# Tensor engine warm-up at the start of the state-space phase: what triggers it, how many filler matmuls it issues, and filler after the first transpose

A Trainium2 kernel in raw Bass, reviewed for correctness before it was run.

## The reference

~~~python
import numpy as np
import jax
import jax.numpy as jnp
def _softmax(x, axis=-1):
    return jax.nn.softmax(x, axis=axis)
def _gelu(x):
    return jax.nn.gelu(x, approximate=True)
def _silu(x):
    return jax.nn.silu(x)
def _sigmoid(x):
    return jax.nn.sigmoid(x)
def _layernorm(x, axis=-1, eps=1e-05):
    m = jnp.mean(x, axis=axis, keepdims=True)
    v = jnp.var(x, axis=axis, keepdims=True)
    return (x - m) / jnp.sqrt(v + eps)
def _scatter_add(tgt, idx, src, axis=0):
    return tgt.at[idx].add(src)
def _segment_sum(src, seg, n):
    return jax.ops.segment_sum(src, seg, n)
kernel_name = 'mk_macaron_d1_jaxref_r8_5de910'
def setup_inputs(seed: int=0):
    np.random.seed(seed)
    _w = jnp.asarray
    def _L0_attn_setup():
        import jax, jax.numpy as jnp
        import numpy as np
        BATCH, SEQ, D_MODEL, STATE_DIM = (8, 256, 128, 128)
        def _cayley_circulant_eigenvalues(a_params, n):
            half_n = n // 2
            a_full = jnp.zeros((n,), dtype=a_params.dtype)
            a_full = a_full.at[1:half_n].set(a_params[:half_n - 1])
            a_full = a_full.at[half_n + 1:].set(-a_params[:half_n - 1][::-1])
            omega = jnp.fft.fft(a_full).imag
            w2 = omega * omega
            denom = 1.0 + w2
            return ((1.0 - w2) / denom + 1j * (-2.0 * omega / denom)).astype(jnp.complex64)
        key = jax.random.key(seed)
        k1, k2, k3, k4 = jax.random.split(key, 4)
        u = jax.random.normal(k1, (BATCH, SEQ, D_MODEL), dtype=jnp.float32)
        a_params = jax.random.normal(k2, (STATE_DIM // 2,), dtype=jnp.float32) * 0.1
        B_w = jax.random.normal(k3, (STATE_DIM, D_MODEL), dtype=jnp.float32) / np.sqrt(D_MODEL).astype(np.float32)
        C_w = jax.random.normal(k4, (D_MODEL, STATE_DIM), dtype=jnp.float32) / np.sqrt(STATE_DIM).astype(np.float32)
        D = jnp.zeros((D_MODEL,), dtype=jnp.float32)
        return {'u': u, 'a_params': a_params, 'B_w': B_w, 'C_w': C_w, 'D': D}
    _L0_attn_in = _L0_attn_setup()
    def _L0_ffn_setup():
        import jax, jax.numpy as jnp
        import numpy as np
        B, S, D = (4, 256, 128)
        E = 8
        F = 512
        T = B * S
        CAP = 160
        key = jax.random.key(seed)
        k1, k2, k3, k4 = jax.random.split(key, 4)
        inputs = jax.random.normal(k1, (B, S, D), dtype=jnp.float32)
        gate_w = jax.random.normal(k2, (D, E), dtype=jnp.float32) / np.sqrt(D)
        w1 = jax.random.normal(k3, (E, D, F), dtype=jnp.float32) / np.sqrt(D)
        w2 = jax.random.normal(k4, (E, F, D), dtype=jnp.float32) / np.sqrt(F)
        return {'inputs': inputs, 'gate_w': gate_w, 'w1': w1, 'w2': w2}
    _L0_ffn_in = _L0_ffn_setup()
    _d = {'L0_attn_u': _L0_attn_in['u'], 'L0_attn_a_params': _L0_attn_in['a_params'], 'L0_attn_B_w': _L0_attn_in['B_w'], 'L0_attn_C_w': _L0_attn_in['C_w'], 'L0_attn_D': _L0_attn_in['D'], 'L0_ffn_gate_w': _L0_ffn_in['gate_w'], 'L0_ffn_w1': _L0_ffn_in['w1'], 'L0_ffn_w2': _L0_ffn_in['w2']}
    _x0 = _d['L0_attn_u']
    _d['L0_attn_u'] = jax.random.normal(jax.random.fold_in(jax.random.key(seed), 1), (8, 512, 128), dtype=_x0.dtype)
    del _x0
    return _d
def reference(L0_attn_u, L0_attn_a_params, L0_attn_B_w, L0_attn_C_w, L0_attn_D, L0_ffn_gate_w, L0_ffn_w1, L0_ffn_w2):
    def _L0_attn_ref(u, a_params, B_w, C_w, D):
        import jax, jax.numpy as jnp
        import numpy as np
        BATCH, SEQ, D_MODEL, STATE_DIM = (8, 256, 128, 128)
        def _cayley_circulant_eigenvalues(a_params, n):
            half_n = n // 2
            a_full = jnp.zeros((n,), dtype=a_params.dtype)
            a_full = a_full.at[1:half_n].set(a_params[:half_n - 1])
            a_full = a_full.at[half_n + 1:].set(-a_params[:half_n - 1][::-1])
            omega = jnp.fft.fft(a_full).imag
            w2 = omega * omega
            denom = 1.0 + w2
            return ((1.0 - w2) / denom + 1j * (-2.0 * omega / denom)).astype(jnp.complex64)
        n = B_w.shape[0]
        lambdas = _cayley_circulant_eigenvalues(a_params, n)
        Bu = jnp.einsum('bsd,nd->bsn', u, B_w)
        def step(h, bu_t):
            Wh = jnp.fft.ifft(lambdas * jnp.fft.fft(h.astype(jnp.float32))).real.astype(h.dtype)
            h_new = Wh + bu_t
            return (h_new, h_new)
        h0 = jnp.zeros((u.shape[0], n), dtype=u.dtype)
        _, hs = jax.lax.scan(step, h0, jnp.swapaxes(Bu, 0, 1))
        y = jnp.einsum('sbn,dn->bsd', hs, C_w) + D * u
        return y
    def _L0_ffn_ref(inputs, gate_w, w1, w2):
        import jax, jax.numpy as jnp
        import numpy as np
        B, S, D = (4, 256, 128)
        E = 8
        F = 512
        T = B * S
        CAP = 160
        tokens = inputs.reshape(-1, D)
        logits = tokens @ gate_w
        probs = jax.nn.softmax(logits, axis=-1)
        expert_idx = jnp.argmax(probs, axis=-1)
        mask1 = jax.nn.one_hot(expert_idx, E, dtype=tokens.dtype)
        pos = (jnp.cumsum(mask1, axis=0) - 1.0).astype(jnp.int32)
        sec_mask = mask1[:, :, None] * jax.nn.one_hot(pos, CAP, dtype=tokens.dtype)
        combine_weights = probs[:, :, None] * sec_mask
        expert_input = jnp.einsum('tec,td->ecd', sec_mask, tokens)
        h = jax.nn.relu(jnp.einsum('ecd,edf->ecf', expert_input, w1))
        expert_output = jnp.einsum('ecf,efd->ecd', h, w2)
        out = jnp.einsum('tec,ecd->td', combine_weights, expert_output)
        return out.reshape(inputs.shape)
    x = L0_attn_u
    x = x + 0.5 * _L0_ffn_ref(_layernorm(x, axis=-1), L0_ffn_gate_w, L0_ffn_w1, L0_ffn_w2)
    x = x + _L0_attn_ref(_layernorm(x, axis=-1), L0_attn_a_params, L0_attn_B_w, L0_attn_C_w, L0_attn_D)
    x = x + 0.5 * _L0_ffn_ref(_layernorm(x, axis=-1), L0_ffn_gate_w, L0_ffn_w1, L0_ffn_w2)
    return x
_drawn_inputs = setup_inputs
def setup_inputs(seed=0):
    import zlib
    import numpy as np
    out = dict(_drawn_inputs(seed))
    spreads = {'L0_attn_D': (0.0, 0.8)}
    factors = {}
    for name, (base, spread) in spreads.items():
        noise = np.random.default_rng([zlib.crc32(name.encode()), seed]).standard_normal(out[name].shape)
        drawn = base * np.exp(spread * noise) if base else spread * noise
        out[name] = jnp.asarray(drawn.astype(out[name].dtype))
    for name, factor in factors.items():
        out[name] = (out[name] * factor).astype(out[name].dtype)
    return out
~~~

## The kernel before

This version passed the check below.

Parts that the change does not touch are left out, as marked.

~~~python
import concourse.bass as bass
from concourse import mybir
from contextlib import ExitStack
def macaron_moe_ssm_kernel(nc, x_in, x_turned, a_params, b_w, c_w_turned, d_skip, gate_w, w1, w2, const_center, const_early, const_late, out):
    F32, F16, BF16, I16, I32, U32 = (mybir.dt.float32, mybir.dt.float16, mybir.dt.bfloat16, mybir.dt.int16,
                                     mybir.dt.int32, mybir.dt.uint32)
    ALU, ACT, AX = mybir.AluOpType, mybir.ActivationFunctionType, mybir.AxisListType.X
    NB, SEQ, D = x_in.shape
    E, _, F = w1.shape
    P = 128
    T = NB * SEQ
    TB = SEQ // P
    NT = T // P
    CAP = 160
    SLOTS = E * CAP
    NS = SLOTS // P
    FC = F // P
    HC = FC // 2
    Q = 32
    SW = 64
    NSTRIP = SLOTS // SW
    PIECES = [[(0, NB)], [(0, 3), (3, 6), (6, NB)]]
    TURNED = [(0, 4), (4, NB - 1)]
    HALF = NT // 2
    WARM_START, WARM_SLOTS, WARM_SSM = 5, 9, 8
    SKIP = 2.0 * T
    EPS = 1e-5
    ctx = ExitStack()
    with ctx:
        def sb(name, shape, dt=F32):
            return ctx.enter_context(nc.sbuf_tensor(name, shape, dt))
        def sem(name):
            return ctx.enter_context(nc.semaphore(name))
        bank = [ctx.enter_context(nc.psum_tensor(f"bank{i}", [P, 512], F32)) for i in range(8)]
        center = sb("center", [P, P])
        ce = sb("ce", [P, const_early.shape[1]])
        cl = sb("cl", [P, const_late.shape[1]])
        at = [0]
        def part(n):
            at[0] += n
            return ce[:, at[0] - n:at[0]]
        ident, sines = part(P), part(P)
        tri_less_one, rev, iota_place, iota_strip, token_code = part(P), part(E), part(SW), part(NSTRIP), part(NT)
        basis_in, basis_out, basis_turned = cl[:, 0:2 * P], cl[:, 2 * P:3 * P], cl[:, 3 * P:4 * P]
        tri_bf = sb("tri_bf", [P, P], BF16)
        rev_bf = sb("rev_bf", [P, E], BF16)
        token_half = sb("token_half", [P, NT], F16)
        strip_no = sb("strip_no", [P, NSTRIP, NT], I16)
        place_no = sb("place_no", [P, SW, NT], I16)
        warm_in = sb("warm_in", [P, SEQ], BF16)
        ones_bf = sb("ones_bf", [P, P], BF16)
        restart = [[sb(f"restart{n}_{k}", [P, E, (b1 - b0) * TB], BF16) for k, (b0, b1) in enumerate(PIECES[n])]
                   for n in range(2)]
        eps = sb("eps", [P, 1])
        par = sb("par", [P // 2, 1])
        bw = sb("bw", [P, D])
        cwT = sb("cwT", [P, D])
        dsk = sb("dsk", [P, D])
        gate = sb("gate", [P, E])
        gate_c = sb("gate_c", [P, Q])
        w1s = sb("w1s", [P, E, F])
        w2s = sb("w2s", [P, E, FC, D])
        xt = sb("xt", [P, T])
        x1 = sb("x1", [P, NT, D])
        x2 = sb("x2", [P, NT, D])
        xT = sb("xT", [P, 2, SEQ])
        lgT = sb("lgT", [P, 2, SEQ])
        top = sb("top", [P, NT])
        is_top = sb("is_top", [P, NT, E], BF16)
        key = sb("key", [P, NT, E], BF16)
        top_key = sb("top_key", [P, NT])
        chosen = [[sb(f"chosen{n}_{k}", [P, E, (b1 - b0) * TB], BF16) for k, (b0, b1) in enumerate(PIECES[n])]
                  for n in range(2)]
        counted = [[sb(f"counted{n}_{k}", [P, E, (b1 - b0) * TB], BF16) for k, (b0, b1) in enumerate(PIECES[n])]
                   for n in range(2)]
        own_count = sb("own_count", [P, E, NT])
        count = sb("count", [P, NT])
        over = sb("over", [P, NT])
        slot_f = sb("slot_f", [P, NT])
        slot_i = sb("slot_i", [P, NT], I16)
        split_i = sb("split_i", [P, 2, NT], I16)
        hot_place = sb("hot_place", [P, SW, NT], F16)
        hot_strip = sb("hot_strip", [P, NSTRIP, NT], F16)
        hot_tok = sb("hot_tok", [P, NSTRIP, NT], F16)
        unfilled = sb("unfilled", [SW, NSTRIP])
        below = sb("below", [SW, NSTRIP])
        tok_low = sb("tok_low", [SW, NSTRIP])
        tok_high = sb("tok_high", [SW, NSTRIP])
        tok = sb("tok", [P, NS], U32)
        xg = sb("xg", [P, NS, D])
        xc = sb("xc", [P, NS, D])
        xcT = sb("xcT", [P, SLOTS])
        gstat = sb("gstat", [P, NS, 6])
        gmv = sb("gmv", [P, NS, 2])
        gsd = sb("gsd", [P, NS])
        table_load = sb("table_load", [P, 2])
        grs = sb("grs", [P, NS])
        lg = sb("lg", [P, NS, E])
        lgx = sb("lgx", [P, NS])
        pe_ = sb("prob_e", [P, NS, E])
        psm = sb("prob_sum", [P, NS])
        prc = sb("prob_rc", [P, NS])
        gscale = sb("gscale", [P, NS])
        hT = sb("hT", [P, 2, FC, CAP])
        eoT = sb("eoT", [P, SLOTS])
        xnew = sb("xnew", [P, NS, D])
        om = sb("om", [P, 4])
        ct = sb("ct", [P, SEQ + 1])
        st = sb("st", [P, SEQ + 1])
        tmp = sb("tmp", [P, 2, SEQ // 2])
        bt = sb("bt", [P, 2 * P])
        g1 = sb("g1", [P, D])
        g2 = sb("g2", [P, D])
        sstat = sb("sstat", [P, 2, TB, 6])
        smv = sb("smv", [P, 2, TB, 2])
        ssd = sb("ssd", [P, 2, TB])
        srs = sb("srs", [P, 2, TB])
        snb = sb("snb", [P, 2, TB])
        u = sb("u", [P, 2, TB, D])
        ud = sb("ud", [P, TB, D])
        w = sb("w", [P, 2, TB, D])
        uT = sb("uT", [P, 2, SEQ])
        vq = sb("vq", [P, SEQ])
        va = sb("va", [P, SEQ])
        vb = sb("vb", [P, SEQ])
        z = sb("z", [P, SEQ])
        zc = sb("zc", [P, 2, SEQ])
        zs = sb("zs", [P, 2, SEQ])
        x1_dram = nc.dram_tensor("x1_scratch", [T, D], F32, kind="Internal").ap()
        x_rows = x_in.rearrange("b s d -> (b s) d")
        out_rows = out.rearrange("b s d -> (b s) d")
        def tiles(rows, b):
            return rows[b * SEQ:(b + 1) * SEQ, :].rearrange("(c p) d -> p c d", p=P)
        warm_set, eps_set, place_set, d_center = sem("warm_set"), sem("eps_set"), sem("place_set"), sem("d_center")
        d_early, d_late, d_gate, d_par, d_bw, d_cw, d_dsk = (sem(f"d_{n}") for n in
                                                             ("early", "late", "gate", "par", "bw", "cw", "dsk"))
        d_w1 = [sem(f"d_w1_{i}") for i in range(2)]
        d_w2 = [sem(f"d_w2_{i}") for i in range(2)]
        d_xt = [sem(f"d_xt{b}") for b in range(NB)]
        d_x1 = [sem(f"d_x1_{b}") for b in range(NB)]
        d_fill = sem("d_fill")
        d_gather = [sem(f"d_gather{j}") for j in range(NS)]
        d_scatter = sem("d_scatter")
        d_out = sem("d_out")
        pool_set, pool_chain, dve_chain = sem("pool_set"), sem("pool_chain"), sem("dve_chain")
        set_ps, set_sb = sem("set_ps"), sem("set_sb")
        gate_ps, gate_sb, omega_ps, tables = sem("gate_ps"), sem("gate_sb"), sem("omega_ps"), sem("tables")
        xT_ps, xT_sb, logits = sem("xT_ps"), sem("xT_sb"), sem("logits")
        lgT_ps, lgT_sb = sem("lgT_ps"), sem("lgT_sb")
        def piece(n, k):
            return n * len(PIECES[0]) + k
        def hot_parts(n, k):
            t0, t1 = (b * TB for b in PIECES[n][k])
            return [(t0, (t0 + t1) // 2), ((t0 + t1) // 2, t1)] if n == 0 else [(t0, t1)]
        marked, ranked, rank_read, hot, placed, indexed = (sem(n) for n in ("marked", "ranked", "rank_read", "hot",
                                                                            "placed", "indexed"))
        centered, slotT_ps, slotT_sb, slot_logits = (sem(n) for n in ("centered", "slotT_ps", "slotT_sb", "slot_logits"))
        gvar, gsd_r, lg_r, pe_r = (sem(n) for n in ("gvar", "gsd_r", "lg_r", "pe_r"))
        h_ps, h_sb, eo_ps, eo_sb, row_ps, row_sb = (sem(n) for n in ("h_ps", "h_sb", "eo_ps", "eo_sb", "row_ps", "row_sb"))
        svar, ssd_r, snb_r, u_r, ud_r, w_r = (sem(n) for n in ("svar", "ssd_r", "snb_r", "u_r", "ud_r", "w_r"))
        uT_ps, uT_sb, v_ps, vq_sb, va_r, vb_r, z_r = (sem(n) for n in ("uT_ps", "uT_sb", "v_ps", "vq_sb", "va_r", "vb_r", "z_r"))
        zc_r, zs_r, y_ps, x2_r = (sem(n) for n in ("zc_r", "zs_r", "y_ps", "x2_r"))
        def experts_before(j):
            return -(-(j + 1) * P // CAP)
        def tiles_before(e):
            return -(-(e + 1) * CAP // P)
        pe_steps = [(s[0], int(s[1])) for s in
                    "i0 x1 i1 x2 u0 i2 u1 i3 d0 i4 l0 l1 i5 d1 l2 i6 u2 l3 i7 i8 d2 i9 u3 l4 l5 l6 l7 l8 l9 u4 d3 o0 o1 u5 d4".split()]
        dve_steps = [(s[0], int(s[1])) for s in "i0 i1 i2 i3 i4 i5 d0 i6 i7 d1 i8 i9 d2 p7 l0 f0 d3".split()]
        pe_steps += [(s[0], int(s[1])) for s in "o2 o3 u6 d5 o4 o5 u7 d6 o6 o7 d7 o8 o9".split()]
        dve_steps += [(s[0], int(s[1])) for s in "o0 o1 d4 o2 p8 o3 d5 o4 o5 d6 o6 o7 d7 o8 o9".split()]
        act_steps = [(s[0], int(s[1])) for s in
                     "i0 i1 u0 i2 u1 i3 i4 i5 i6 u2 i7 i8 g0 i9 u3 u4 e0 u5 u6 u7".split()]
        block = ctx.enter_context(nc.Block())
        @block.sync
        def _(sp):
            sp.dma_start(center[:, :], const_center).then_inc(d_center, 16)
            for b in range(NB):
                sp.dma_start(xt[:, b * SEQ:(b + 1) * SEQ], x_turned[:, b * SEQ:(b + 1) * SEQ]).then_inc(d_xt[b], 16)
            sp.dma_start(bw[:, :], b_w).then_inc(d_bw, 16)
            sp.dma_start(cwT[:, :], c_w_turned).then_inc(d_cw, 16)
            sp.dma_start(cl[:, :], const_late).then_inc(d_late, 16)
            for i in range(2):
                h = slice(i * E // 2, (i + 1) * E // 2)
                sp.dma_start(w1s[:, h, :], w1[h].rearrange("e d f -> d e f")).then_inc(d_w1[i], 16)
                for e in range(i * E // 2, (i + 1) * E // 2):
                    sp.dma_start(w2s[:, e, :, :], w2[e].rearrange("(c p) d -> p c d", p=P)).then_inc(d_w2[i], 16)
            sp.dma_start(dsk[:, :], d_skip.partition_broadcast(P)).then_inc(d_dsk, 16)
            sp.wait_ge(d_gather[NS - 1], 16)
            sp.dma_start(x1_dram, x_rows).then_inc(d_fill, 16)
            sp.wait_ge(d_fill, 16)
            sp.wait_ge(d_scatter, 16 * NS)
            for b in range(NB):
                sp.dma_start(x1[:, b * TB:(b + 1) * TB, :], tiles(x1_dram, b)).then_inc(d_x1[b], 16)
            for b in range(NB):
                sp.wait_ge(x2_r, b + 1)
                sp.dma_start(tiles(out_rows, b), x2[:, b * TB:(b + 1) * TB, :]).then_inc(d_out, 16)
            sp.wait_ge(d_out, 16 * NB)
            sp.wait_ge(d_scatter, 16 * NS * 2)
        @block.gpsimd
        def _(pool):
            links = [0]
            def link(ins):
                links[0] += 1
                ins.then_inc(pool_chain, 1)
                pool.wait_ge(pool_chain, links[0])
            nc.gpsimd.memset(ones_bf[:, :], 1.0)
            nc.gpsimd.memset(warm_in[:, :], 1.0).then_inc(warm_set, 1)
            nc.gpsimd.memset(eps[:, :], EPS).then_inc(eps_set, 1)
            for n in range(2):
                for mask in restart[n]:
                    link(nc.gpsimd.memset(mask[:, :, :], 1.0))
                    nc.gpsimd.memset(mask[:, :, 0:1], 0.0)
            pool.wait_ge(d_early, 16)
            nc.gpsimd.tensor_copy(rev_bf[:, :], rev)
            nc.gpsimd.tensor_copy(tri_bf[:, :], tri_less_one).then_inc(pool_set, 1)
            nc.gpsimd.tensor_copy(strip_no[:, :, :], iota_strip.unsqueeze(2).broadcast_to([P, NSTRIP, NT]))
            nc.gpsimd.tensor_copy(token_half[:, :], token_code).then_inc(pool_set, 1)
            nc.gpsimd.memset(xg[:, :, :], 0.0).then_inc(pool_set, 1)
            def gather(n):
                pool.wait_ge(indexed, n + 1)
                pool.wait_ge(pool_set, 3)
                if n == 1:
                    pool.wait_ge(d_out, 16 * NB)
                    pool.wait_ge(row_sb, NS)
# ... lines 226 to 229 left out
            def scatter(n):
                if n == 0:
                    pool.wait_ge(d_fill, 16)
                for j in range(NS):
                    pool.wait_ge(row_sb, n * NS + j + 1)
                    pool.indirect_dma_start((x1_dram, out_rows)[n],
                                            bass.IndirectOffsetOnAxis(ap=tok[:, j:j + 1], axis=0),
                                            xnew[:, j, :], None,
                                            bounds_check=T - 1, oob_is_err=False).then_inc(d_scatter, 16)
            gather(0)
            scatter(0)
# ... lines 241 to 356 left out
        def _(dve):
# ... lines 358 to 362 left out
            V = nc.vector
# ... lines 364 to 452 left out
            def index(n):
# ... lines 454 to 459 left out
                if n == 1:
                    dve.wait_ge(d_scatter, 16 * NS)
                for r in range(P // SW):
                    ins = V.scalar_tensor_tensor(tok[r * SW:(r + 1) * SW, :], tok_high[:, r::P // SW], float(HALF * P),
# ... lines 464 to 514 left out
            def stats(b):
                dve.wait_ge(d_x1[b], 16)
                for c in range(TB):
                    ins = V.bn_stats(sstat[:, b % 2, c, :], x1[:, b * TB + c, :])
# ... lines 519 to 526 left out
                dve.wait_ge(ssd_r, b + 1)
                if b >= 2:
                    dve.wait_ge(u_r, b - 1)
                link(V.reciprocal(srs[:, b % 2, :], ssd[:, b % 2, :]))
                V.scalar_tensor_tensor(snb[:, b % 2, :], smv[:, b % 2, :, 0], -1.0, srs[:, b % 2, :],
                                       ALU.mult, ALU.mult).then_inc(snb_r, 1)
            def add_back(b):
                dve.wait_ge(y_ps, b + 1)
                dve.wait_ge(w_r, b + 1)
                V.tensor_tensor(x2[:, b * TB:(b + 1) * TB, :], bank[6][:, :].rearrange("p (c d) -> p c d", c=TB),
                                w[:, b % 2, :, :], ALU.add).then_inc(x2_r, 1)
            for i in range(-2, NB + 1):
                if 0 <= i < NB:
                    dve.wait_ge(v_ps, i + 1)
                    V.tensor_tensor(va[:, :], bank[4][:, :], ct[:, 0:SEQ], ALU.mult).then_inc(va_r, 1)
                if i + 2 < NB:
                    stats(i + 2)
                if i >= 1:
                    add_back(i - 1)
                if i + 2 < NB:
                    shift(i + 2)
                if 0 <= i < NB:
                    dve.wait_ge(va_r, i + 1)
                    dve.wait_ge(vb_r, i + 1)
                    if i >= 1:
                        dve.wait_ge(zs_r, i)
                    V.tensor_tensor_scan(z[:, :], va[:, :], vb[:, :], 0.0, ALU.add, ALU.add).then_inc(z_r, 1)
                    dve.wait_ge(z_r, i + 1)
                    if i >= 2:
                        dve.wait_ge(y_ps, i - 1)
                    V.tensor_tensor(zc[:, i % 2, :], z[:, :], ct[:, 0:SEQ], ALU.mult).then_inc(zc_r, 1)
                for k, (_, b1) in enumerate(PIECES[1][:-1]):
                    if i == b1 + 1:
                        mark(1, k)
                    if i == b1 + 2:
                        make_hot(1, k)
            mark(1, len(PIECES[1]) - 1)
            make_hot(1, len(PIECES[1]) - 1)
            index(1)
            slots(1)
        @block.tensor
        def _(pe):
            M = nc.tensor.matmul
            def keep_warm(n):
                for _ in range(n):
                    M(bank[4][:, :], ones_bf[:, :], warm_in[:, :], start=True, stop=True)
            pe.wait_ge(warm_set, 1)
            keep_warm(WARM_START)
            pe.wait_ge(d_center, 16)
            pe.wait_ge(d_gate, 16)
            M(bank[5][:, 0:E], center[:, :], gate[:, :], start=True, stop=True).then_inc(gate_ps, 1)
            keep_warm(1)
            pe.wait_ge(gate_sb, 1)
            def omega():
                pe.wait_ge(d_early, 16)
                pe.wait_ge(d_par, 16)
                M(bank[5][:, E:E + 1], sines[0:P // 2, :], par[:, :], start=True, stop=True).then_inc(omega_ps, 1)
            def turn_x2(b):
                pe.wait_ge(x2_r, b + 1)
                if b >= 1:
                    pe.wait_ge(xT_sb, b)
                for c in range(TB):
                    ins = nc.tensor.transpose(bank[1][:, c * P:(c + 1) * P], x2[:, b * TB + c, :], ident)
                ins.then_inc(xT_ps, 1)
            def gate_turned(k):
                for j, b in enumerate(range(*TURNED[k])):
                    pe.wait_ge(d_xt[b], 16)
                    ins = M(bank[2 + k][j * Q:(j + 1) * Q, :], gate_c[:, :], xt[:, b * SEQ:(b + 1) * SEQ],
                            start=True, stop=True)
                    if b + 1 < TURNED[k][1]:
                        keep_warm(2)
                ins.then_inc(lgT_ps, 1)
                keep_warm(2)
            def turn_logits(k):
                rows = (TURNED[k][1] - TURNED[k][0]) * Q
                pe.wait_ge(lgT_sb, k + 1)
                for c in range(TB):
                    ins = nc.tensor.transpose(bank[2 + k][:, c * rows:(c + 1) * rows],
                                              lgT[0:rows, k, c * P:(c + 1) * P], ident[0:rows, 0:rows])
                ins.then_inc(logits, 1)
            def gate_last():
                pe.wait_ge(d_xt[NB - 1], 16)
                for c in range(TB):
                    t = (NB - 1) * TB + c
                    ins = M(bank[1][:, c * E:(c + 1) * E], xt[:, t * P:(t + 1) * P], gate_c[:, 0:E],
                            start=True, stop=True)
                ins.then_inc(logits, 1)
            def gate_x2(b):
                k = [b0 <= b < b1 for b0, b1 in PIECES[1]].index(True)
                pe.wait_ge(xT_sb, b + 1)
                if k >= 2 and b == PIECES[1][k][0]:
                    pe.wait_ge(rank_read, piece(1, k - 2) + 1)
                for c in range(TB):
                    t = (b - PIECES[1][k][0]) * TB + c
                    ins = M(bank[2 + k % 2][:, t * E:(t + 1) * E], xT[:, b % 2, c * P:(c + 1) * P], gate_c[:, 0:E],
                            start=True, stop=True)
                ins.then_inc(logits, 1)
            def rank(n, k):
                wd = (PIECES[n][k][1] - PIECES[n][k][0]) * TB
                pe.wait_ge(marked, piece(n, k) + 1)
                q = bank[2 + k % 2][:, 0:wd * E].rearrange("p (e t) -> p e t", e=E)
                for before in range(k):
                    last = (PIECES[n][before][1] - PIECES[n][before][0]) * TB - 1
                    M(q, ones_bf[:, :], counted[n][before][:, :, last:last + 1].broadcast_to([P, E, wd]),
                      start=(before == 0), stop=False)
                M(q, ones_bf[:, :], counted[n][k][:, :, :], start=(k == 0), stop=False)
                M(q, tri_bf[:, :], chosen[n][k][:, :, :], start=False, stop=True).then_inc(ranked, 1)
            def place(n, k):
                for part_no, (t0, t1) in enumerate(hot_parts(n, k)):
                    pe.wait_ge(hot, sum(len(hot_parts(m, j)) for m, j in ((0, 0), (1, 0), (1, 1), (1, 2)) if (m, j) < (n, k))
                               + part_no + 1)
                    for t in range(t0, t1):
                        ins = M(bank[7][0:SW, 0:NSTRIP], hot_place[:, :, t], hot_tok[:, :, t],
                                start=(t == 0), stop=(t == NT - 1))
                if k == len(PIECES[n]) - 1:
                    ins.then_inc(placed, 1)
            def slots(n):
                for kind, i in pe_steps:
                    if kind == "x":
                        keep_warm(i)
                    elif kind == "i":
                        pe.wait_ge(centered, n * NS + i + 1)
                        if i >= 2:
                            pe.wait_ge(slotT_sb, n * NS + i - 1)
                        nc.tensor.transpose(bank[i % 2][:, 0:P], xc[:, i, :], ident)\
                            .then_inc(slotT_ps, 1)
                    elif kind == "l":
                        pe.wait_ge(slotT_sb, n * NS + i + 1)
                        pe.wait_ge(indexed, n + 1)
                        ins = M(bank[2][:, i * E:(i + 1) * E], xcT[:, i * P:(i + 1) * P], gate[:, :], start=True, stop=True)
                        if i == NS - 1:
                            ins.then_inc(slot_logits, 1)
                    elif kind == "u":
                        if n == 0 and i % (E // 2) == 0:
                            pe.wait_ge(d_w1[i // (E // 2)], 16)
                        pe.wait_ge(slotT_sb, n * NS + tiles_before(i))
                        for half in range(2):
                            if i >= 1:
                                pe.wait_ge(h_sb, n * 2 * E + 2 * (i - 1) + half + 1)
                            for c in range(HC):
                                ch = half * HC + c
                                ins = M(bank[4 + half][:, c * CAP:(c + 1) * CAP],
                                        w1s[:, i, ch * P:(ch + 1) * P], xcT[:, i * CAP:(i + 1) * CAP],
                                        start=True, stop=True)
                            ins.then_inc(h_ps, 1)
                    elif kind == "d":
                        if n == 0 and i % (E // 2) == 0:
                            pe.wait_ge(d_w2[i // (E // 2)], 16 * (E // 2))
                        pe.wait_ge(h_sb, n * 2 * E + 2 * i + 2)
                        if i >= 2:
                            pe.wait_ge(eo_sb, n * E + i - 1)
                        for c in range(FC):
                            ins = M(bank[6 + i % 2][:, 0:CAP], w2s[:, i, c, :], hT[:, i % 2, c, :],
                                    start=(c == 0), stop=(c == FC - 1))
                        ins.then_inc(eo_ps, 1)
                    else:
                        pe.wait_ge(eo_sb, n * E + min(E, experts_before(i)))
                        if i == 0:
                            pe.wait_ge(lg_r, n + 1)
                        if i >= 2:
                            pe.wait_ge(row_sb, n * NS + i - 1)
                        nc.tensor.transpose(bank[2 + i % 2][:, 0:P], eoT[:, i * P:(i + 1) * P], ident)\
                            .then_inc(row_ps, 1)
            gate_turned(0)
            omega()
            turn_logits(0)
            gate_turned(1)
            turn_logits(1)
            gate_last()
            pe.wait_ge(d_late, 16)
            pe.wait_ge(d_bw, 16)
            pe.wait_ge(d_cw, 16)
            M(bank[6][:, 0:2 * P], bw[:, :], basis_in, start=True, stop=True)
            M(bank[4][:, 0:P], basis_out, cwT[:, :], start=True, stop=True)
            M(bank[4][:, P:2 * P], basis_turned, cwT[:, :], start=True, stop=True).then_inc(set_ps, 1)
            pe.wait_ge(pool_set, 1)
            rank(0, 0)
            pe.wait_ge(tables, 1)
            keep_warm(16)
            place(0, 0)
            keep_warm(24)
            slots(0)
            def turn_u(b):
                pe.wait_ge(u_r, b + 1)
                if b >= 1:
                    pe.wait_ge(uT_sb, b)
                for c in range(TB):
                    ins = nc.tensor.transpose(bank[0][:, c * P:(c + 1) * P], u[:, b % 2, c, :], ident)
                ins.then_inc(uT_ps, 1)
            def read_out(b):
                pe.wait_ge(zc_r, b + 1)
                pe.wait_ge(zs_r, b + 1)
                if b >= 1:
                    pe.wait_ge(x2_r, b)
                for c in range(TB):
                    cs = slice(c * P, (c + 1) * P)
                    M(bank[6][:, cs], zc[:, b % 2, cs], g1[:, :], start=True, stop=False)
                    ins = M(bank[6][:, cs], zs[:, b % 2, cs], g2[:, :], start=False, stop=True)
                ins.then_inc(y_ps, 1)
            pe.wait_ge(row_sb, NS)
            pe.wait_ge(d_x1[0], 16)
            keep_warm(WARM_SSM)
            turn_u(0)
            for i in range(NB + 2):
                if i < NB:
                    pe.wait_ge(uT_sb, i + 1)
                    if i >= 1:
                        pe.wait_ge(va_r, i)
                        pe.wait_ge(vq_sb, i)
                    M(bank[4][:, :], bt[:, 0:P], uT[:, i % 2, :], start=True, stop=True)
                    M(bank[5][:, :], bt[:, P:2 * P], uT[:, i % 2, :], start=True, stop=True).then_inc(v_ps, 1)
                if i - 2 == NB - 2:
                    gate_x2(i - 2)
                if 0 <= i - 1 < NB:
                    read_out(i - 1)
                if i + 1 < NB:
                    turn_u(i + 1)
                for k, (_, b1) in enumerate(PIECES[1][:-1]):
                    if i == b1 + 2:
                        rank(1, k)
                    if i == b1 + 3 and b1 + 3 <= NB:
                        place(1, k)
                if 0 <= i - 2 < NB - 2 or i - 2 == NB - 1:
                    gate_x2(i - 2)
                if 0 <= i - 1 < NB:
                    turn_x2(i - 1)
            for k, (_, b1) in enumerate(PIECES[1][:-1]):
                if b1 + 3 > NB:
                    place(1, k)
            rank(1, len(PIECES[1]) - 1)
            place(1, len(PIECES[1]) - 1)
            pe.wait_ge(indexed, 2)
            keep_warm(WARM_SLOTS)
            slots(1)
def shape_constants(np, P, E, SW, NSTRIP, NT):
    n = np.arange(P)
    eye = np.eye(P)
    k = np.arange(P) % (P // 2)
    rows = np.arange(1, P + 1)
    sines = -2.0 * np.sin(2 * np.pi * ((rows[:, None] * k[None, :]) % P) / P)
    sines[P // 2 - 1:, :] = 0.0
    low = (np.arange(NT)[None, :] % (NT // 2)) * P + n[:, None] + 1.0
    token_code = np.where(np.arange(NT)[None, :] < NT // 2, low, -low)
    early = np.concatenate([
        eye, sines,
        (n[:, None] <= n[None, :]).astype(float) - 1.0,
        np.tile(E - np.arange(E), (P, 1)), np.tile(np.arange(SW), (P, 1)), np.tile(np.arange(NSTRIP), (P, 1)), token_code], axis=1)
    q = np.arange(P // 2)
    cos = np.cos(2 * np.pi * ((n[:, None] * q[None, :]) % P) / P)
    sin = np.sin(2 * np.pi * ((n[:, None] * q[None, :]) % P) / P)
    alt = (-1.0) ** n
    re_in, im_in = cos, -sin
    im_in[:, 0] = alt
    re_out, im_out = 2.0 / P * cos, -2.0 / P * sin
    re_out[:, 0], im_out[:, 0] = 1.0 / P, alt / P
    late = np.concatenate([re_in, im_in, im_in, -re_in, re_out, im_out, im_out, -re_out], axis=1)
    return (eye - 1.0 / P).astype(np.float32), early.astype(np.float32), late.astype(np.float32)
def kernel(**inputs):
    import numpy as np
    import concourse.bacc as bacc
    from concourse.bass_utils import run_bass_kernel_spmd
    ins = {n: np.ascontiguousarray(inputs[n]) for n in (
        "L0_attn_u", "L0_attn_a_params", "L0_attn_B_w", "L0_attn_C_w", "L0_attn_D", "L0_ffn_gate_w", "L0_ffn_w1", "L0_ffn_w2")}
    x = ins["L0_attn_u"]
    shape, n_experts = x.shape, ins["L0_ffn_w1"].shape[0]
    center, early, late = shape_constants(np, 128, n_experts, 64, n_experts * 160 // 64, shape[0] * shape[1] // 128)
    arrays = {
        "x": x, "x_turned": np.ascontiguousarray(x.reshape(-1, shape[2]).T), "a_params": ins["L0_attn_a_params"],
        "b_w": ins["L0_attn_B_w"], "c_w_turned": np.ascontiguousarray(ins["L0_attn_C_w"].T), "d_skip": ins["L0_attn_D"],
        "gate_w": ins["L0_ffn_gate_w"], "w1": ins["L0_ffn_w1"], "w2": ins["L0_ffn_w2"],
        "const_center": center, "const_early": early, "const_late": late}
    nc = bacc.Bacc("TRN2", target_bir_lowering=False, num_devices=1)
    args = [nc.dram_tensor(n, a.shape, mybir.dt.from_np(a.dtype), kind="ExternalInput").ap()
            for n, a in arrays.items()]
    out = nc.dram_tensor("out", shape, mybir.dt.float32, kind="ExternalOutput").ap()
    macaron_moe_ssm_kernel(nc, *args, out)
    r = run_bass_kernel_spmd(nc, [arrays], core_ids=[0])
    return r.results[0]["out"]
~~~

## The change

The change aims to have the tensor engine's clock already raised when the state-space phase begins. The filler matmuls no longer wait until the first block of `x1` has been loaded back. They start when most of the first round of scatters has been counted, and there are more of them (26 instead of 8) to cover the rest of the scatter, the reload and the normalisation of block 0. Two further fillers follow `turn_u(0)` to cover the copy of the transposed block out of PSUM.

~~~diff
--- before.py
+++ after.py
@@ -21,9 +21,9 @@
     NSTRIP = SLOTS // SW
     PIECES = [[(0, NB)], [(0, 3), (3, 6), (6, NB)]]
     TURNED = [(0, 4), (4, NB - 1)]
     HALF = NT // 2
-    WARM_START, WARM_SLOTS, WARM_SSM = 5, 9, 8
+    WARM_START, WARM_SLOTS, WARM_SSM = 5, 9, 26
     SKIP = 2.0 * T
     EPS = 1e-5
     ctx = ExitStack()
     with ctx:
@@ -723,11 +723,12 @@
                     M(bank[6][:, cs], zc[:, b % 2, cs], g1[:, :], start=True, stop=False)
                     ins = M(bank[6][:, cs], zs[:, b % 2, cs], g2[:, :], start=False, stop=True)
                 ins.then_inc(y_ps, 1)
             pe.wait_ge(row_sb, NS)
-            pe.wait_ge(d_x1[0], 16)
+            pe.wait_ge(d_scatter, 16 * (NS - 2))
             keep_warm(WARM_SSM)
             turn_u(0)
+            keep_warm(2)
             for i in range(NB + 2):
                 if i < NB:
                     pe.wait_ge(uT_sb, i + 1)
                     if i >= 1:
~~~

## The check

The check is the build for the chip, then a run in the instruction-level simulator with its race detector on. The run must end, and the outputs must be finite and agree with the reference within bounds. The ways it can end:

A. it passes
B. a data race: two accesses to the same memory (SBUF, PSUM or DRAM) that nothing orders, a PSUM bank conflict among them
C. a semaphore race: a wait that different increments can meet, or an increment or clear that is not ordered with a wait and can change what the wait sees
D. deadlock or hang: instructions wait on each other for ever, whether the build finds the cycle, the simulator stops, or the run times out
E. NaN or inf turns up in an output or on the way
F. wrong values: finite, but they differ from the reference by more than the check allows
G. a read of memory that was never written or still holds another tile's data, or an access out of bounds
H. the build refuses the kernel: no space, an operand or instruction that the hardware rules do not allow, or a check of the builder such as low-precision accumulation
I. the chip stops the program with an error

## The review, before the run

**Data order after losing `pe.wait_ge(d_x1[0], 16)`.** The PE never reads `x1` itself. `turn_u(0)` reads `u` behind `pe.wait_ge(u_r, b + 1)`. `u` derives from `x1` through `stats`, which begins with `dve.wait_ge(d_x1[b], 16)`. Dropping the PE's own wait exposes no operand.

**Bank 4, the target of the fillers.**
- Its last users in `slots(0)` are the `u` steps. Step `d7` waits for `h_sb` 16, so every hidden half has been read out before the last two `o` steps.
- `pe.wait_ge(row_sb, NS)` still precedes the fillers, as before.
- The two new fillers sit between `turn_u(0)` (bank 0) and the first `M(bank[4][:, :], bt[:, 0:P], ...)`. All are PE instructions in program order.
- The first reader of bank 4 waits for `v_ps`, which is incremented after the fillers. Safe.

**Bank 0.** `turn_u(0)` overwrites the slot transposes. Step `u7` waited for `slotT_sb` to reach `tiles_before(7)` = 10, so all ten have been read. Safe.

**Operands and numerics of the fillers.** `ones_bf` and `warm_in` are set once and covered by `warm_set`. Each filler writes 128.0 with `start=True`, and the real matmul also uses `start=True`. No value reaches an output.

**Deadlock.** `scatter(0)` needs `row_sb` 1 to 10, `d_fill` and the gathered indices. The PE has issued all of `slots(0)` before the new wait. `d_fill` depends on `d_gather[NS - 1]`, not on later PE work. The count reaches 160, so a wait for 128 ends.

**Round two.** `scatter(1)` increments only after `index(1)`, which waits for 160 and depends on later PE work. Those increments cannot meet the new wait.

**The new wait on `d_scatter`.** This place deserves the least trust. `pe.wait_ge(d_scatter, 16 * (NS - 2))` asks for 128. Pool issues ten indirect DMAs, each with `.then_inc(d_scatter, 16)`, for a total of 160. Between two of them Pool waits only for `row_sb`, never for the previous scatter's completion, so several can be in flight.

The value 128 can therefore be reached by scatters 0 to 7, by 0 to 6 plus 8, or by partial counts from several. The Trainium skill's "DMA: Bandwidth & Descriptors" page says DMAs from one queue are not ordered in completion. It also says that a threshold on a semaphore shared by DMAs in flight can be met by a later DMA's increments.

By the time the PE has passed `row_sb` 10, Pool may already have issued scatters 8 and 9. Their increments are not ordered against this wait.

Every other visible DMA wait avoids this situation:
- `d_xt` and `d_x1` have one semaphore per transfer, and `d_gather` has one per transfer of a round.
- `d_w2` is awaited at its full `16 * (E // 2)`.
- `d_out` is awaited at `16 * NB`.
- `d_scatter` was awaited only at 160 and 320, the ends of its two rounds.

The new wait is the first at a partial sum of concurrent DMAs. Nothing reads scattered data on its strength, so the numbers would stay right. A detector that judges semaphores by which increments can satisfy a wait would still reject it, whatever the wait protects. It would pass only if the detector treats one queue's DMAs as completing in order, or ignores waits that guard no data.

**Chances.** A 27%, B 3%, C 66%, D 1%, E 0.5%, F 1%, G 0.5%, H 0.5%, I 0.5%.

Forecast: C.

## The result

The version failed with a semaphore race.

~~~text
SemaphoreRace: PE (I-1689) waits for semaphore $142 d_scatter >= 128, which can be met by Pool (I-164) (incremented it to 16), Pool (I-168) (incremented it to 32), Pool (I-172) (incremented it to 48), Pool (I-176) (incremented it to 64), Pool (I-180) (incremented it to 80), Pool (I-184) (incremented it to 96), Pool (I-188) (incremented it to 112), Pool (I-192) (incremented it to 128) and also by Pool (I-172) (incremented it to 48), Pool (I-176) (incremented it to 64), Pool (I-180) (incremented it to 80), Pool (I-184) (incremented it to 96), Pool (I-188) (incremented it to 112), Pool (I-192) (incremented it to 128), Pool (I-196) (incremented it to 144), Pool (I-200) (incremented it to 160): on hardware the wait may pass after either.
~~~

## The repair

A later version passed the same check. Against the failing version:

~~~diff
--- before.py
+++ after.py
@@ -16,19 +16,19 @@
     NS = SLOTS // P
     FC = F // P
     HC = FC // 2
     Q = 32
     SW = 64
     NSTRIP = SLOTS // SW
     PIECES = [[(0, NB)], [(0, 3), (3, 6), (6, NB)]]
     TURNED = [(0, 4), (4, NB - 1)]
     HALF = NT // 2
-    WARM_START, WARM_SLOTS, WARM_SSM = 5, 9, 26
+    WARM_START, WARM_SLOTS, WARM_SSM = 5, 9, 17
     SKIP = 2.0 * T
     EPS = 1e-5
     ctx = ExitStack()
     with ctx:
         def sb(name, shape, dt=F32):
             return ctx.enter_context(nc.sbuf_tensor(name, shape, dt))
         def sem(name):
             return ctx.enter_context(nc.semaphore(name))
         bank = [ctx.enter_context(nc.psum_tensor(f"bank{i}", [P, 512], F32)) for i in range(8)]
@@ -718,19 +718,20 @@
                 pe.wait_ge(zs_r, b + 1)
                 if b >= 1:
                     pe.wait_ge(x2_r, b)
                 for c in range(TB):
                     cs = slice(c * P, (c + 1) * P)
                     M(bank[6][:, cs], zc[:, b % 2, cs], g1[:, :], start=True, stop=False)
                     ins = M(bank[6][:, cs], zs[:, b % 2, cs], g2[:, :], start=False, stop=True)
                 ins.then_inc(y_ps, 1)
             pe.wait_ge(row_sb, NS)
-            pe.wait_ge(d_scatter, 16 * (NS - 2))
+            keep_warm(WARM_SSM)
+            pe.wait_ge(d_x1[0], 16)
             keep_warm(WARM_SSM)
             turn_u(0)
             keep_warm(2)
             for i in range(NB + 2):
                 if i < NB:
                     pe.wait_ge(uT_sb, i + 1)
                     if i >= 1:
                         pe.wait_ge(va_r, i)
                         pe.wait_ge(vq_sb, i)
~~~

## Which parts matter

Each of these was run through the same check:

- only the part of the repair at lines 25 to 25 (from `WARM_START, WARM_SLOTS, WARM_SSM = 5, 9, 26`) of the failing version: failed with a semaphore race, as before
- only the part of the repair at lines 727 to 727 (from `pe.wait_ge(d_scatter, 16 * (NS - 2))`) of the failing version: passed the check

## Why

**The fault.** The line is `pe.wait_ge(d_scatter, 16 * (NS - 2))`. With `E` = 8 and `CAP` = 160, `SLOTS` is 1280 and `NS` is 1280 / 128 = 10, so the wait asks for 128.

In `scatter(0)` Pool issues ten indirect DMAs, each ending in `.then_inc(d_scatter, 16)`, for a total of 160. Before each one Pool waits only for `row_sb` (`pool.wait_ge(row_sb, n * NS + j + 1)`), and once for `d_fill`. It never waits for the previous scatter to complete, so the ten increments are unordered among themselves.

Nothing holds the last two scatters back until the PE has passed its wait either. The PE first waits `pe.wait_ge(row_sb, NS)`, and that same count of 10 lets Pool issue the tenth scatter. When the PE reaches the new wait, all ten may be in flight.

**The message.** It lists ten Pool instructions, I-164 to I-200 in steps of four, taking the count from 16 to 160. These are trips `j` = 0 to 9 of `scatter(0)`. It then gives two sets that satisfy the wait:
- I-164 to I-192, trips 0 to 7, which is 8 × 16 = 128.
- I-172 to I-200, trips 2 to 9, which is also 128.

In the second set the first two scatters are not counted, so they need not have finished when the wait passes. A wait for 128 out of 160 unordered increments does not say which scatters are done.

Of the waits on `d_scatter` that the printed code already had, `sp.wait_ge(d_scatter, 16 * NS)` and `dve.wait_ge(d_scatter, 16 * NS)` ask for the whole first round, and SP's last wait asks for both rounds. Only one set of ten makes 160. Round two cannot add to it early, because `index(1)` itself waits for 160 and the second-round `row_sb` counts come from `slots(1)`, later in the PE's program.

**The repair.** The run of parts decides. Replacing the `d_scatter` wait with `keep_warm(WARM_SSM)` and `pe.wait_ge(d_x1[0], 16)` passed alone, with `WARM_SSM` still 26. Lowering `WARM_SSM` to 17 alone failed as before, so the filler count has nothing to do with the race. The two fillers after `turn_u(0)` are in both the failing and the passing version and are harmless too.

`d_x1[0]` has one producer, SP's load of block 0, so 16 can be met in only one way. SP issues that load after its own wait for 160. This is a cure, because the ambiguous wait is gone. Some of the filler now runs before the wait instead of being triggered by a partial count.

**What is not settled.** The part that passed both removes the old wait and adds a filler burst and a new wait. Removing the wait alone was not run. The printed code suggests it would be enough, since `turn_u(0)` takes its operand behind `pe.wait_ge(u_r, b + 1)`; the lines that write `u` are left out. Waiting for the full `16 * NS` on the PE, or giving each scatter its own semaphore, was not run either.

## On a chip

The ambiguity is real on a chip: the Trainium skill's "DMA: Bandwidth & Descriptors" page says DMAs on one queue need not complete in order and that increments of DMAs sharing a semaphore can fill each other's count. In the printed code the wait guards only filler matmuls into bank 4, which read constants and are overwritten, so the expected harm is an uncertain warm-up start and not wrong values. This rests on that page and the code; no chip run is shown.

## The review in hindsight

The review forecast C and named the right line. The deciding step was to ask what separates two increments of the same semaphore: "Between two of them Pool waits only for `row_sb`, never for the previous scatter's completion". It then put the numbers against each other, 128 asked for and 160 available, and noticed that passing `row_sb` 10 leaves scatters 8 and 9 free to be in flight.

Comparing the wait with the other DMA waits sharpened the point, because those use one semaphore per transfer or a full total. It also kept apart two questions that are easily merged: whether any data depends on the wait, and whether the wait has one meaning. It found the first harmless and still expected the checker to reject the second.

Its example of an alternative set was 0 to 6 plus 8, while the tool printed trips 2 to 9. Both are the same fault.

## What to carry to other kernels

When a wait is moved to an intermediate count of a semaphore that several DMAs increment, check whether each DMA is issued only after the previous one has completed. If not, an intermediate count need not say which DMAs are done. Before waiting for a group's full total instead, check that no later increment can arrive before the wait passes; a semaphore per DMA avoids sharing the count. The race detector rejected this wait although, in the printed code, it only times filler work and guards no data. For a warm-up trigger, look for a count that can be met in one way, such as that of `d_x1[0]`, which one DMA increments and on which the repair's second filler burst waits.
